# Phase-1 weight-splitting schedule: step table for the preparation units and ordering of their discarded PSUM output

A Trainium2 kernel in raw Bass, reviewed for correctness before it was run.

## The reference

~~~python
import numpy as np
import jax
import jax.numpy as jnp
def _softmax(x, axis=-1):
    return jax.nn.softmax(x, axis=axis)
def _gelu(x):
    return jax.nn.gelu(x, approximate=True)
def _silu(x):
    return jax.nn.silu(x)
def _sigmoid(x):
    return jax.nn.sigmoid(x)
def _layernorm(x, axis=-1, eps=1e-05):
    m = jnp.mean(x, axis=axis, keepdims=True)
    v = jnp.var(x, axis=axis, keepdims=True)
    return (x - m) / jnp.sqrt(v + eps)
def _scatter_add(tgt, idx, src, axis=0):
    return tgt.at[idx].add(src)
def _segment_sum(src, seg, n):
    return jax.ops.segment_sum(src, seg, n)
kernel_name = 'mk_adaln_ffn_d1_seqx_r4_e85548'
def setup_inputs(seed: int=0):
    np.random.seed(seed)
    _w = jnp.asarray
    def _rec_inputs():
        import jax
        import jax.numpy as jnp
        _rk = jax.random.key(seed)
        x = 7.971e-05 + 1 * jax.random.normal(jax.random.fold_in(_rk, 1), (16, 256, 256), jnp.float32)
        _lenS = 256 - jax.random.randint(jax.random.fold_in(_rk, 7), (16,), 0, max(1, 256 // 4) + 1, jnp.int32)
        _lenS2 = 256 - jax.random.randint(jax.random.fold_in(_rk, 8), (16,), 0, max(1, 256 // 4) + 1, jnp.int32)
        itok_B_0_6 = jax.random.randint(jax.random.fold_in(_rk, 11), (16,), 0, 7, jnp.int32)
        return (x, itok_B_0_6)
    x, itok_B_0_6 = _rec_inputs()
    def _L0_cond_setup():
        import jax, jax.numpy as jnp
        import numpy as np
        N_PROFILES = 8
        HIDDEN = 256
        BOTTLENECK = 128
        EPS = 1e-05
        key = jax.random.key(seed)
        ks = jax.random.split(key, 8)
        B, S, H, K, P = (16, 512, HIDDEN, BOTTLENECK, N_PROFILES)
        down_w = jax.random.normal(ks[0], (P, H, K), dtype=jnp.float32) * (1.0 / np.sqrt(H))
        down_b = jax.random.normal(ks[1], (P, K), dtype=jnp.float32) * 0.01
        up_w = jax.random.normal(ks[2], (P, K, H), dtype=jnp.float32) * (1.0 / np.sqrt(K))
        up_b = jax.random.normal(ks[3], (P, H), dtype=jnp.float32) * 0.01
        ln_g = jnp.ones((P, H), dtype=jnp.float32)
        ln_b = jnp.zeros((P, H), dtype=jnp.float32)
        hidden = jax.random.normal(ks[4], (B, S, H), dtype=jnp.float32)
        profile_ids = jax.random.randint(ks[5], (B,), 0, P)
        return {'hidden': hidden, 'profile_ids': profile_ids, 'down_w': down_w, 'down_b': down_b, 'up_w': up_w, 'up_b': up_b, 'ln_g': ln_g, 'ln_b': ln_b}
    _L0_cond_all = _L0_cond_setup()
    _L0_cond_in = {k: v for k, v in _L0_cond_all.items() if k in ('down_w', 'down_b', 'up_w', 'up_b', 'ln_g', 'ln_b')}
    del _L0_cond_all
    def _L0_ffn_setup():
        import jax, jax.numpy as jnp
        import numpy as np
        TOP_K = 2
        def _mlp(x, w1, b1, w2, b2):
            h = jax.nn.gelu(jnp.einsum('bsd,di->bsi', x, w1) + b1)
            return jnp.einsum('bsi,id->bsd', h, w2) + b2
        key = jax.random.key(seed)
        ks = jax.random.split(key, 8)
        B, S, D, I, E = (2, 512, 256, 1024, 8)
        s_in = 1.0 / np.sqrt(D)
        s_mid = 1.0 / np.sqrt(I)
        return {'x': jax.random.normal(ks[0], (B, S, D), jnp.float32), 'gate_w': jax.random.normal(ks[1], (D, E), jnp.float32) * s_in, 'gate_b': jnp.zeros((E,), jnp.float32), 'sh_w1': jax.random.normal(ks[2], (D, I), jnp.float32) * s_in, 'sh_b1': jnp.zeros((I,), jnp.float32), 'sh_w2': jax.random.normal(ks[3], (I, D), jnp.float32) * s_mid, 'sh_b2': jnp.zeros((D,), jnp.float32), 'ew1': jax.random.normal(ks[4], (E, D, I), jnp.float32) * s_in, 'eb1': jnp.zeros((E, I), jnp.float32), 'ew2': jax.random.normal(ks[5], (E, I, D), jnp.float32) * s_mid, 'eb2': jnp.zeros((E, D), jnp.float32)}
    _L0_ffn_all = _L0_ffn_setup()
    _L0_ffn_in = {k: v for k, v in _L0_ffn_all.items() if k in ('gate_w', 'gate_b', 'sh_w1', 'sh_b1', 'sh_w2', 'sh_b2', 'ew1', 'eb1', 'ew2', 'eb2')}
    del _L0_ffn_all
    return {'x': x, 'itok_B_0_6': itok_B_0_6, 'L0_cond_down_w': _L0_cond_in['down_w'], 'L0_cond_down_b': _L0_cond_in['down_b'], 'L0_cond_up_w': _L0_cond_in['up_w'], 'L0_cond_up_b': _L0_cond_in['up_b'], 'L0_cond_ln_g': _L0_cond_in['ln_g'], 'L0_cond_ln_b': _L0_cond_in['ln_b'], 'L0_ffn_gate_w': _L0_ffn_in['gate_w'], 'L0_ffn_gate_b': _L0_ffn_in['gate_b'], 'L0_ffn_sh_w1': _L0_ffn_in['sh_w1'], 'L0_ffn_sh_b1': _L0_ffn_in['sh_b1'], 'L0_ffn_sh_w2': _L0_ffn_in['sh_w2'], 'L0_ffn_sh_b2': _L0_ffn_in['sh_b2'], 'L0_ffn_ew1': _L0_ffn_in['ew1'], 'L0_ffn_eb1': _L0_ffn_in['eb1'], 'L0_ffn_ew2': _L0_ffn_in['ew2'], 'L0_ffn_eb2': _L0_ffn_in['eb2']}
def reference(x, itok_B_0_6, L0_cond_down_w, L0_cond_down_b, L0_cond_up_w, L0_cond_up_b, L0_cond_ln_g, L0_cond_ln_b, L0_ffn_gate_w, L0_ffn_gate_b, L0_ffn_sh_w1, L0_ffn_sh_b1, L0_ffn_sh_w2, L0_ffn_sh_b2, L0_ffn_ew1, L0_ffn_eb1, L0_ffn_ew2, L0_ffn_eb2):
    import jax
    import jax.numpy as jnp
    def _L0_cond_ref(hidden, profile_ids, down_w, down_b, up_w, up_b, ln_g, ln_b):
        import jax, jax.numpy as jnp
        import numpy as np
        N_PROFILES = 8
        HIDDEN = 256
        BOTTLENECK = 128
        EPS = 1e-05
        Wd = down_w[profile_ids]
        bd = down_b[profile_ids][:, None]
        Wu = up_w[profile_ids]
        bu = up_b[profile_ids][:, None]
        g = ln_g[profile_ids][:, None]
        b = ln_b[profile_ids][:, None]
        z = jax.nn.relu(jnp.einsum('bsh,bhk->bsk', hidden, Wd) + bd)
        y = hidden + jnp.einsum('bsk,bkh->bsh', z, Wu) + bu
        mu = jnp.mean(y, axis=-1, keepdims=True)
        var = jnp.mean(jnp.square(y - mu), axis=-1, keepdims=True)
        return (y - mu) * jax.lax.rsqrt(var + EPS) * g + b
    def _L0_ffn_ref(x, gate_w, gate_b, sh_w1, sh_b1, sh_w2, sh_b2, ew1, eb1, ew2, eb2):
        import jax, jax.numpy as jnp
        import numpy as np
        TOP_K = 2
        def _mlp(x, w1, b1, w2, b2):
            h = jax.nn.gelu(jnp.einsum('bsd,di->bsi', x, w1) + b1)
            return jnp.einsum('bsi,id->bsd', h, w2) + b2
        E = ew1.shape[0]
        router_probs = jax.nn.softmax(jnp.einsum('bsd,de->bse', x, gate_w) + gate_b, axis=-1)
        expert_values, expert_indices = jax.lax.top_k(router_probs, k=TOP_K)
        expert_values = expert_values / (jnp.sum(expert_values, axis=-1, keepdims=True) + 1e-09)
        h = jax.nn.gelu(jnp.einsum('bsd,edi->bsei', x, ew1) + eb1)
        all_outputs = jnp.einsum('bsei,eid->bsed', h, ew2) + eb2
        one_hot = jax.nn.one_hot(expert_indices, E, dtype=x.dtype)
        weights_E = (one_hot * expert_values[..., None]).sum(axis=2)
        moe_out = jnp.einsum('bse,bsed->bsd', weights_E, all_outputs)
        return x + _mlp(x, sh_w1, sh_b1, sh_w2, sh_b2) + moe_out
    x = x + _L0_ffn_ref(_L0_cond_ref(x, itok_B_0_6, L0_cond_down_w, L0_cond_down_b, L0_cond_up_w, L0_cond_up_b, L0_cond_ln_g, L0_cond_ln_b), L0_ffn_gate_w, L0_ffn_gate_b, L0_ffn_sh_w1, L0_ffn_sh_b1, L0_ffn_sh_w2, L0_ffn_sh_b2, L0_ffn_ew1, L0_ffn_eb1, L0_ffn_ew2, L0_ffn_eb2)
    return x
_drawn_inputs = setup_inputs
def setup_inputs(seed=0):
    import zlib
    import numpy as np
    out = dict(_drawn_inputs(seed))
    spreads = {'L0_cond_ln_g': (1.0, 0.2),
     'L0_cond_ln_b': (0.0, 0.1),
     'L0_ffn_gate_b': (0.0, 0.1),
     'L0_ffn_sh_b1': (0.0, 0.1),
     'L0_ffn_sh_b2': (0.0, 0.1),
     'L0_ffn_eb1': (0.0, 0.339),
     'L0_ffn_eb2': (0.0, 0.1)}
    factors = {'L0_cond_down_b': 3.595, 'L0_cond_up_b': 3.505}
    for name, (base, spread) in spreads.items():
        noise = np.random.default_rng([zlib.crc32(name.encode()), seed]).standard_normal(out[name].shape)
        drawn = base * np.exp(spread * noise) if base else spread * noise
        out[name] = jnp.asarray(drawn.astype(out[name].dtype))
    for name, factor in factors.items():
        out[name] = (out[name] * factor).astype(out[name].dtype)
    return out
~~~

## The kernel before

This version passed the check below.

Parts that the change does not touch are left out, as marked.

~~~python
import concourse.bass as bass
from concourse import mybir
from contextlib import ExitStack
F32 = mybir.dt.float32
F16 = mybir.dt.float16
I32 = mybir.dt.int32
U32 = mybir.dt.uint32
ALU = mybir.AluOpType
ACT = mybir.ActivationFunctionType
AX = mybir.AxisListType
ABSMAX = bass.bass_isa.ReduceOp.absmax
B, S, D = 16, 256, 256
NE, I = 8, 1024
P = 128
NT = B * S // P
TS = 256
NF = 2 * B * S // TS
NX = NF - 1 + NE
FULL = (2 * B * S - NE * (TS - 1)) // TS
SLOTS = NX * TS
EXPMASK = 0x7F800000
TINY = 1e-30
GR = 16
class Lane:
    def __init__(self, sem):
        self.sem, self.done, self.queue, self.passed = sem, 0, [], {}
    def wait(self, *tokens):
        for token in tokens:
            if token is None:
                continue
            sem, value = token
# ... lines 32 to 43 left out
        return (slot[0], slot[1])
    def play(self, eng):
        for step in self.queue:
            step(eng)
def adaln_moe(nc, x, ids, wpack, vecs, gnb, gate_w, gate_b, w1, w2, b1, b2, out):
    ctx = ExitStack()
    with ctx:
        def sb(name, shape, dt):
            return ctx.enter_context(nc.sbuf_tensor(name, shape, dt))
        def sem(name):
            return ctx.enter_context(nc.semaphore(name))
        def slot(name):
            return [sem(name), 0]
        xs_d = nc.dram_tensor("xs_sorted", (SLOTS, D), F32, kind="Internal").ap()
        ys_d = nc.dram_tensor("ys_sorted", (SLOTS, D), F32, kind="Internal").ap()
        ws_d = nc.dram_tensor("w_split", (NE, 2, P, 2 * 2048), F16, kind="Internal").ap()
        prm_d = nc.dram_tensor("prm", (NE, P, 16), F32, kind="Internal").ap()
        pe, act, dve, pool, sp = (Lane(sem(n)) for n in ("pe_n", "act_n", "dve_n", "pool_n", "sp_n"))
        acc = sb("acc", [P, NT, D], F32)
        xl = sb("xl", [P, NT, D], F32)
        xTh = sb("xTh", [P, B, 2 * TS], F16)
        xTl = sb("xTl", [P, B, 2 * TS], F16)
        wsh = sb("wsh", [P, 2, 2, 2048], F16)
        wreg = sb("wreg", [P, 8192], F32)
        stage01 = sb("stage01", [P, 2, 2048], F32)
        ereg = sb("ereg", [P, 4096], F32)
        hf = sb("hf", [P, 4, 512], F32)
        hh = sb("hh", [P, 2, 2048], F16)
        hl = sb("hl", [P, 2, 2048], F16)
        b2s = sb("b2s", [P, D], F32)
        prm = sb("prm_t", [P, 3, 16], F32)
        prms = sb("prms", [P, 16], F32)
        prmw = sb("prmw", [P, 2, 16], F32)
        Lt = sb("Lt", [P, NT * NE], F32)
        zT = sb("zT", [P, 2, D], F32)
        ident = sb("ident", [P, P], F32)
        tri = sb("tri", [P, P], F32)
        ones = sb("ones", [P, P], F32)
        gw = sb("gw", [P, 2, NE], F32)
        gb = sb("gb", [P, NE], F32)
        gnb_t = sb("gnb_t", [P, 32], F32)
        b1t = sb("b1t", [P, NE + 1, 8], F32)
        mxs = sb("mxs", [P, NE + 3], F32)
        mxa = sb("mxa", [P, NE + 3], F32)
        sm = sb("sm", [P, 32], F32)
        idt = sb("idt", [1, B], I32)
        etab = sb("etab", [1, NX + 1], I32)
        st = sb("st", [P, 3, 2, 6], F32)
        mv = sb("mv", [P, 3, 2, 2], F32)
        rs = sb("rs", [P, 3, 5, 2], F32)
        wt = sb("wt", [P, 2, NT], F32)
        pos = sb("pos", [P, 2, NT], I32)
        stage = [stage01[:, 0, :], stage01[:, 1, :], ereg[:, 0:2048], ereg[:, 2048:4096]]
        xg = ereg[:, 0:1024].rearrange("p (s j d) -> p s j d", s=2, j=2)
        xgh = ereg[:, 1024:1536].bitcast(F16).rearrange("p (s n) -> p s n", s=2)
        xgl = ereg[:, 1536:2048].bitcast(F16).rearrange("p (s n) -> p s n", s=2)
        yo = ereg[:, 2048:3072].rearrange("p (s j d) -> p s j d", s=2, j=2)
        b2t = ereg[:, 3072:3840].rearrange("p (s d) -> p s d", s=3)
        def views(at, width, n):
            return [wreg[:, a:a + width] for a in range(at, at + n * width, width)]
        wpk = views(0, 513, 3)
        xT = views(1540, 512, 2)
        yb = views(2564, 512, 3)
        xlT = wreg[:, 4100:4612]
        row = views(4612, 3 * D, 2)
        vec = views(6148, 2 * D, 3)
        rt = views(0, 256, 3)
        small = views(768, 1024, 1)[0]
        we = wreg[:, :].bitcast(F16).rearrange("p (s m h n) -> p s m h n", s=2, m=2, h=2)
        hf16 = hf[:, :, :].rearrange("p a b -> p (a b)").bitcast(F16).rearrange("p (h n) -> p h n", h=2)
        yg = xl[:, :, :].rearrange("p (r two) d -> p r two d", two=2)
        H = [ctx.enter_context(nc.psum_tensor(f"H{i}", [P, 512], F32)) for i in range(4)]
        Y = [ctx.enter_context(nc.psum_tensor(f"Y{i}", [P, 512], F32)) for i in range(2)]
        T = [ctx.enter_context(nc.psum_tensor(f"T{i}", [P, 512], F32)) for i in range(2)]
        PG = (H[3], H[2])
        d_small, d_ids, d_zero, d_sc = slot("d_small"), slot("d_ids"), slot("d_zero"), slot("d_sc")
        d_x = [slot(f"d_x{i}") for i in range(B)]
        d_wp = [slot(f"d_wp{i}") for i in range(3)]
        d_row = [slot(f"d_row{i}") for i in range(2)]
        d_st = [slot(f"d_st{i}") for i in range(4)]
        d_ws = [slot(f"d_ws{i}") for i in range(7)]
        d_pw = [slot(f"d_pw{i}") for i in range(2)]
        d_w1 = [slot(f"d_w1{i}") for i in range(2)]
        d_w2 = [slot(f"d_w2{i}") for i in range(2)]
        d_xg = [slot(f"d_xg{i}") for i in range(2)]
        d_pr = [slot(f"d_pr{i}") for i in range(3)]
        d_ys = [slot(f"d_ys{i}") for i in range(2)]
        d_g = [slot(f"d_g{i}") for i in range(GR)]
        d_out = slot("d_out")
        t_zero = dve.do(lambda e: e.memset(xl[:, 24:32, :], 0.0))
        dve.do(lambda e: e.memset(prmw[:, :, :], 0.0))
        zrows = xl[:, 24:32, :].rearrange("p a n -> p (a n)")
        xs_v = xs_d[FULL * TS:SLOTS, :].rearrange("(p a) d -> p (a d)", p=P)
        n0 = (NX - FULL) * TS * D // P
        clears = list(range(0, n0, 2048))
        t_xs0 = [None]
        def clear_rows():
            if clears:
                a = clears.pop(0)
                n = min(2048, n0 - a)
                act.wait(t_zero)
                t_xs0[0] = act.dma(d_zero, lambda e: e.dma_start(xs_v[:, a:a + n], zrows[:, 0:n]))
        t_ids = sp.dma(d_ids, lambda e: e.dma_start(idt[:, :], ids.rearrange("(a b) -> a b", a=1)))
        t_x = [None] * B
        def load_x(b):
            t_x[b] = sp.dma(d_x[b], lambda e: e.dma_start(
                acc[:, 2 * b:2 * b + 2, :], x[b].rearrange("(j p) d -> p j d", p=P)))
        t_wp, t_row = [None] * B, [None] * B
        free_wp, free_row = [None] * 3, [None] * 2
        def load_adapter(b):
            sp.wait(free_wp[b % 3])
            def make(e):
                r = e.value_load(idt[0:1, b:b + 1], min_val=0, max_val=NE - 1)
                return e.dma_start(wpk[b % 3], wpack[bass.ds(r, 1), :, :].rearrange("a p n -> p (a n)"))
            t_wp[b] = sp.dma(d_wp[b % 3], make)
        def load_row(b):
            sp.wait(free_row[b % 2])
            def make(e):
                r = e.value_load(idt[0:1, b:b + 1], min_val=0, max_val=NE - 1)
                return e.dma_start(row[b % 2][0:1, :], vecs[bass.ds(r, 1), :])
            t_row[b] = sp.dma(d_row[b % 2], make)
        t_stage = {}
        free_stage = [(), (), (), ()]
        units = [(NE, 0), (NE, 1)] + [(e, m) for e in range(NE) for m in range(2)]
        def load_stage(u, by=sp):
            ex, m = units[u]
            by.wait(*free_stage[u % 4])
            src = w1[ex].rearrange("(k p) n -> p k n", p=P) if m == 0 else w2[ex].rearrange("(k p) n -> p k n", p=P)
            dst = stage[u % 4].rearrange("p (k n) -> p k n", k=2 if m == 0 else 8)
            t_stage[u] = by.dma(d_st[u % 4], lambda e: e.dma_start(dst, src))
        load_x(0)
        sp.wait(t_ids)
        load_adapter(0)
        load_row(0)
        for dst, src in ((gnb_t[:, :], gnb.rearrange("t e (a c) -> (t e a) c", c=32)),
                         (b1t[:, :, :], b1),
                         (gw[:, :, :], gate_w.rearrange("(k p) e -> p k e", p=P)),
                         (gb[:, :], gate_b.rearrange("(a e) -> a e", a=1).broadcast_to([P, NE])),
                         (b2s[:, :], b2[NE:NE + 1, :].broadcast_to([P, D]))):
            t_small = sp.dma(d_small, lambda e, d=dst, s=src: e.dma_start(d, s, allow_slow_non_contiguous=True))
        load_x(1)
        load_adapter(1)
        load_row(1)
        load_adapter(2)
        load_stage(0, act)
        load_x(2)
        load_stage(1, act)
        for b in range(3, 6):
            load_x(b)
        t_m = pool.do(lambda e: e.memset(ident[:, :], 0.0))
        t_m = pool.do(lambda e: e.memset(ones[:, :], 1.0))
        pool.wait(t_m)
        t_id = pool.do(lambda e: e.affine_select(out=ident[:, :], in_=ident[:, :], compare_op=ALU.not_equal,
                                                 fill=1.0, base=0, pattern=[[-1, P]], channel_multiplier=1))
        t_tri = pool.do(lambda e: e.affine_select(out=tri[:, :], in_=ones[:, :], compare_op=ALU.is_gt,
                                                  fill=0.0, base=0, pattern=[[1, P]], channel_multiplier=-1))
        XS, XI, XM = sm[:, 0:1], sm[:, 1:2], sm[:, 2:3]
        HI_, TMP, WI, HB = sm[:, 3:4], sm[:, 4:5], sm[:, 5:6], sm[:, 6:7]
        def d1(make):
            t = dve.do(make)
            dve.wait(t)
            return t
        def weave(*chains):
            chains = [list(c) for c in chains]
            last = [None] * len(chains)
            while any(chains):
                for i, c in enumerate(chains):
                    if c:
                        dve.wait(last[i])
                        last[i] = c.pop(0)()
            return last
        def v(make):
            return lambda: dve.do(make)
        def pow2_chain(src, inverse, scale):
            return [v(lambda e: e.tensor_scalar(TMP.bitcast(I32), src.bitcast(I32), EXPMASK, None, ALU.bitwise_and)),
                    v(lambda e: e.tensor_scalar(inverse, TMP, TINY, 2.0 ** -14, ALU.max, ALU.mult)),
                    v(lambda e: e.reciprocal(scale, inverse))]
        def pow2(src, inverse, scale):
            t, = weave(pow2_chain(src, inverse, scale))
            dve.wait(t)
            return t
        dve.wait(t_small)
        dve.do(lambda e: e.tensor_reduce(mxs[:, 0:NE + 1], b1t[:, :, :], AX.X, ALU.max, apply_absolute_value=True))
        dve.do(lambda e: e.memset(mxs[:, NE + 1:NE + 3], 0.0))
        dve.wait((dve.sem, dve.done))
        dve.do(lambda e: e.tensor_reduce(mxs[0:64, NE + 1:NE + 2], gnb_t[0:64, :], AX.X, ALU.max,
                                         apply_absolute_value=True))
        t_mxs = dve.do(lambda e: e.tensor_reduce(mxs[64:128, NE + 2:NE + 3], gnb_t[64:128, :], AX.X, ALU.max,
                                                 apply_absolute_value=True))
        pool.wait(t_mxs)
        t_mxa = pool.do(lambda e: e.partition_all_reduce(mxa[:, :], mxs[:, :], P, ABSMAX))
        dve.wait(t_mxa)
        d1(lambda e: e.tensor_scalar(XM, mxa[:, NE + 1:NE + 2], 16.0, mxa[:, NE + 2:NE + 3], ALU.mult, ALU.add))
        XN = sm[:, 7:8]
        bound = sm[:, 24:32].rearrange("p (u q) -> p u q", q=4)
        d1(lambda e: e.tensor_scalar(XN, mxa[:, NE + 1:NE + 2], mxa[:, NE + 2:NE + 3], 256.0, ALU.add, ALU.mult))
        t_xs = pow2(XM, XI, XS)
        dve.do(lambda e: e.tensor_copy(prms[:, 0:8], b1t[:, NE, :]))
        t_lo, t_prmw = {}, {}
        phase1_over = []
        def unit_max(u):
            part = sm[:, 16 + 4 * (u % 2):20 + 4 * (u % 2)]
            if u >= U1:
                unit_out_free(u)
            act.wait(t_stage[u])
            t = None
            for q in range(4):
                to = H[1][:, :] if u < U1 else unit_dst(u)[:, 0, q * 512:(q + 1) * 512]
                if u < U1:
                    act.wait(t)
                t = act.do(lambda e, q=q, to=to: e.activation(to, stage[u % 4][:, q * 512:(q + 1) * 512],
                                                              ACT.Abs, accum_out=part[:, q:q + 1]))
            pool.wait(t)
            t_bound[u] = pool.do(lambda e: e.partition_all_reduce(bound[:, u % 2, :], part, P, ABSMAX))
        UNIT_STEP = [0, 2, 4, 6, 8, 10, 12, 14, 16, 17, 18, 19, 20]
        U1 = len(UNIT_STEP)
        def unit_out_free(u):
            if u >= U1:
                act.wait(*phase1_over)
            if u >= U1 + 4:
                act.wait(t_store[u - 4])
            elif 5 <= u < U1:
                act.wait(t_store[u - 3])
        def unit_dst(u):
            ex, m = units[u]
            if ex == NE:
                return wsh[:, m, :, :]
            if u < U1:
                return (hh[:, :, :], hl[:, :, :], hf16)[u % 3]
            return we[:, u % 4 // 2, u % 2, :, :]
        def unit_prm(u):
            ex, _ = units[u]
            return prms if ex == NE else prmw[:, ex % 2, :]
        def unit_scale(u):
            ex, m = units[u]
            pr = unit_prm(u)
            gm = sm[:, 8:9]
            scale = sm[:, 12 + u % 2:13 + u % 2]
            dve.wait(t_bound[u])
            if ex < NE and ex >= 2 and m == 0:
                dve.wait(t_pwst[ex - 2])
            steps = [v(lambda e: e.tensor_reduce(gm, bound[:, u % 2, :], AX.X, ALU.max))]
            if m == 0:
                if ex < NE:
                    steps.append(v(lambda e: e.tensor_copy(pr[:, 0:8], b1t[:, ex, :])))
                steps += pow2_chain(gm, WI, scale)
                steps += [v(lambda e: e.tensor_scalar(HB, gm, XN, mxa[:, ex:ex + 1], ALU.mult, ALU.add)),
                          v(lambda e: e.tensor_scalar(pr[:, 8:9], WI, XI, None, ALU.mult))]
                steps += pow2_chain(HB, HI_, pr[:, 9:10])
            else:
                steps += pow2_chain(gm, WI, scale)
                steps.append(v(lambda e: e.tensor_scalar(pr[:, 10:11], WI, HI_, None, ALU.mult)))
            done = steps[-1]
            def note():
                t_scale[u] = t_prmw[ex] = done()
                return t_scale[u]
            steps[-1] = note
            return steps
        def unit_high(u):
            hi = unit_dst(u)[:, 0, :]
            unit_out_free(u)
            act.wait(t_scale[u], t_stage[u])
            t_high[u] = act.do(lambda e: e.activation(hi, stage[u % 4], ACT.Copy, scale=sm[:, 12 + u % 2:13 + u % 2]))
        def unit_low(u):
            hi, lo = unit_dst(u)[:, 0, :], unit_dst(u)[:, 1, :]
            dve.wait(t_high[u])
            t_lo[u] = dve.do(lambda e: e.scalar_tensor_tensor(lo, stage[u % 4], sm[:, 12 + u % 2:13 + u % 2], hi,
                                                              ALU.mult, ALU.subtract))
            free_stage[u % 4] = (t_lo[u],)
            if u + 4 < len(units):
                load_stage(u + 4)
            if u >= 2:
                unit_store(u)
        t_store, t_pwst, t_bound, t_scale, t_high = {}, {}, {}, {}, {}
        def unit_store(u):
            ex, m = units[u]
            sp.wait(t_lo[u])
            t_store[u] = sp.dma(d_ws[4 + u % 3 if u < U1 else u % 4], lambda e: e.dma_start(
                ws_d[ex, m, :, :], unit_dst(u).rearrange("p h n -> p (h n)")))
            if m == 1:
                sp.wait(t_prmw[ex])
                t_pwst[ex] = sp.dma(d_pw[ex % 2], lambda e: e.dma_start(prm_d[ex, :, :], prmw[:, ex % 2, :]))
        def v3(a):
            return a.rearrange("p (i e) -> p i e", e=NE)
        L, MX = v3(Lt[:, :]), v3(wreg[:, 7684:7940])
        ixf = wreg[:, 7940:8004].rearrange("p (i q) -> p i q", q=2)
        ix8 = wreg[:, 8004:8036].rearrange("p (r i e) -> p r i e", r=2, e=8)
        MMf = wreg[:, 2048:2304]
        MM, M1, M2, EX, SC = (v3(wreg[:, a:a + 256]) for a in range(2048, 3328, 256))
        r_iota = sb("r_iota", [P, NE], F32)
        i_t = wreg[:, 8036:8036 + NX].bitcast(I32)
        carve = [0]
        def scratch(*shape, parts=P, dt=F32):
            n = 1
            for d_ in shape:
                n *= d_
            a = small[0:parts, carve[0]:carve[0] + n]
            carve[0] += n
            a = a if dt == F32 else a.bitcast(dt)
            return a if len(shape) == 1 else a.rearrange("p (a b) -> p a b", b=shape[1])
        r_iotat = scratch(NX, parts=1)
        rw = scratch(4, NT)
        ce = scratch(8, NE)
        ci = scratch(2, NE, dt=I32)
        posf = scratch(2, NT)
        ge = scratch(NX, NE, parts=1)
        ef = scratch(2, NX, parts=1)
        t = pool.do(lambda e: e.iota(i_t[:, :], pattern=[[1, NX]], base=0, channel_multiplier=0))
        dve.wait(t)
        d1(lambda e: e.tensor_copy(r_iota[:, :], i_t[:, 0:NE]))
        def bc(ap, shape):
            return ap.broadcast_to(shape)
        tk = {}
        def before(name, b):
            return None if b < 0 else tk[name, b]
        def p1_transpose(b):
            pe.wait(t_x[b], t_id)
            pe.wait(before("xT", b - 1))
            for j in range(2):
                for k in range(2):
                    f = pe.do if (j, k) == (1, 1) else pe.more
                    t = f(lambda e, j=j, k=k: e.transpose(T[0][:, k * 256 + j * P:k * 256 + (j + 1) * P],
                                                          acc[:, 2 * b + j, k * P:(k + 1) * P], ident[:, :]))
            tk["tx", b] = t
            act.wait(t, before("z", b - 2))
            tk["xT", b] = act.do(lambda e: e.activation(xT[b % 2], T[0][:, :], ACT.Copy))
        def p1_down(b):
            pe.wait(t_wp[b], tk["xT", b], before("zT", b - 1))
            for k in range(2):
                f = pe.do if k else pe.more
                t = f(lambda e, k=k: e.matmul(H[0][:, 0:256], wpk[b % 3][:, k * P:(k + 1) * P],
                                              xT[b % 2][:, k * 256:(k + 1) * 256], start=k == 0, stop=k == 1))
            tk["z", b] = t
            act.wait(t, before("yp", b - 2))
            tk["zT", b] = act.do(lambda e: e.activation(zT[:, b % 2, :], H[0][:, 0:256], ACT.Relu,
                                                        bias=wpk[b % 3][:, 512:513]))
        def p1_up(b):
            pe.wait(tk["zT", b], before("y", b - 2), t_id)
            for j in range(2):
                o = Y[b % 2][:, j * D:(j + 1) * D]
                f = pe.do if j else pe.more
                t = f(lambda e, j=j, o=o: e.matmul(o, zT[:, b % 2, j * P:(j + 1) * P], wpk[b % 3][:, 256:512],
                                                   start=True, stop=True))
            tk["yp", b] = free_wp[b % 3] = t
            dve.wait(t, tk["xb", b])
            tk["y", b] = d1(lambda e: e.tensor_tensor(yb[b % 3], Y[b % 2][:, :], yb[b % 3], ALU.add))
            for j in range(2):
                t = dve.do(lambda e, j=j: e.bn_stats(st[:, b % 3, j, :], yb[b % 3][:, j * D:(j + 1) * D]))
            dve.wait(t)
            for j in range(2):
                t = dve.do(lambda e, j=j: e.bn_aggr(mv[:, b % 3, j, :], st[:, b % 3, j, :]))
            dve.wait(t)
            r = rs[:, b % 3, :, :]
            tk["var", b] = dve.do(lambda e: e.tensor_scalar(r[:, 0, :], mv[:, b % 3, :, 1], 1e-5, None, ALU.add))
        def p1_tables(b):
            pool.wait(t_row[b], before("xl", b - 3), t_x[b], t_small)
            tk["vec", b] = pool.do(lambda e: e.partition_broadcast(vec[b % 3], row[b % 2][0:1, D:3 * D]))
            t = pool.do(lambda e: e.partition_broadcast(row[b % 2][:, 0:D], row[b % 2][0:1, 0:D]))
            pool.wait(t)
            a = acc[:, 2 * b:2 * b + 2, :]
            tk["xb", b] = free_row[b % 2] = pool.do(lambda e: e.tensor_tensor(
                yb[b % 3].rearrange("p (j d) -> p j d", j=2), a,
                row[b % 2][:, 0:D].unsqueeze(1).broadcast_to([P, 2, D]), ALU.add))
            pool.wait(tk["tx", b])
            tk["b2s", b] = pool.do(lambda e: e.tensor_tensor(
                a, a, b2s[:, :].unsqueeze(1).broadcast_to([P, 2, D]), ALU.add))
        def p1_sqrt(b):
            r = rs[:, b % 3, :, :]
            act.wait(tk["var", b])
            tk["sd", b] = act.do(lambda e: e.activation(r[:, 1, :], r[:, 0, :], ACT.Sqrt))
        def p1_norm(b):
            r = rs[:, b % 3, :, :]
            a = yb[b % 3]
            dve.wait(tk["sd", b])
            def centre():
                dve.wait(tk["vec", b])
                for j in range(2):
                    t = dve.do(lambda e, j=j: e.scalar_tensor_tensor(
                        a[:, j * D:(j + 1) * D], a[:, j * D:(j + 1) * D], mv[:, b % 3, j, 0:1],
                        vec[b % 3][:, 0:D], ALU.subtract, ALU.mult))
                return t
            def scaled():
                dve.wait(t_xs0[0] if b >= 12 else None)
                for j in range(2):
                    t = dve.do(lambda e, j=j: e.scalar_tensor_tensor(
                        xl[:, 2 * b + j, :], a[:, j * D:(j + 1) * D], r[:, 4, j:j + 1],
                        vec[b % 3][:, D:2 * D], ALU.mult, ALU.add))
                tk["xl", b] = t
                return t
            return [v(lambda e: e.reciprocal(r[:, 2, :], r[:, 1, :])),
                    v(lambda e: e.tensor_tensor(r[:, 3, :], r[:, 2, :], r[:, 2, :], ALU.mult)),
                    v(lambda e: e.tensor_tensor(r[:, 3, :], r[:, 3, :], r[:, 0, :], ALU.mult)),
                    v(lambda e: e.tensor_scalar(r[:, 3, :], r[:, 3, :], -0.5, 1.5, ALU.mult, ALU.add)),
                    v(lambda e: e.tensor_tensor(r[:, 4, :], r[:, 2, :], r[:, 3, :], ALU.mult)),
                    centre, scaled]
        def p1_acc(b):
            t = tk["xl", b]
            pool.wait(t, tk["b2s", b])
            tk["acc", b] = pool.do(lambda e: e.tensor_tensor(
                acc[:, 2 * b:2 * b + 2, :], acc[:, 2 * b:2 * b + 2, :], xl[:, 2 * b:2 * b + 2, :], ALU.add))
        def p1_split(b):
            pe.wait(tk["xl", b], before("xlT", b - 1))
            for j in range(2):
                for k in range(2):
                    f = pe.do if (j, k) == (1, 1) else pe.more
                    t = f(lambda e, j=j, k=k: e.transpose(T[1][:, k * 256 + j * P:k * 256 + (j + 1) * P],
                                                          xl[:, 2 * b + j, k * P:(k + 1) * P], ident[:, :]))
            act.wait(t, before("lg", b - 1), before("xlo", b - 1))
            tk["xlT", b] = act.do(lambda e: e.activation(xlT, T[1][:, :], ACT.Copy))
        def p1_high(b):
            act.wait(tk["xlT", b], t_xs)
            tk["xhi", b] = act.do(lambda e: e.activation(xTh[:, b, :], xlT, ACT.Copy, scale=XS))
        def p1_low(b):
            dve.wait(tk["xhi", b])
            tk["xlo", b] = dve.do(lambda e: e.scalar_tensor_tensor(xTl[:, b, :], xlT, XS, xTh[:, b, :],
# ... lines 459 to 473 left out
        def p1_top(b):
# ... lines 475 to 493 left out
            return [logits, largest, which, number]
        for s in range(max(B + 7, UNIT_STEP[-1] + 3)):
            scaling = [u for u in range(U1) if s == UNIT_STEP[u] + 1]
            weave(*[c(s - lag) for lag, c in ((7, p1_top), (4, p1_norm)) if 0 <= s - lag < B],
                  *[unit_scale(u) for u in scaling])
# ... lines 499 to 518 left out
            for u in range(U1):
                if s == UNIT_STEP[u] + 2:
                    unit_low(u)
            for u in range(U1):
                if s == UNIT_STEP[u]:
                    unit_max(u)
            for u in scaling:
                unit_high(u)
        phase1_over += [(l.sem, l.done) for l in (pe, act, pool, dve)]
        NS = 8
        tiles = [("s", b) for b in range(NS)] + [("e", t) for t in range(NX)] + [("s", b) for b in range(NS, B)]
        first_e, last_e = NS, NS + NX - 1
        K = {}
        def prior(name, k, *c):
            if k < 0 or (name in ("t", "xs", "ys") and tiles[k][0] == "s"):
                return None
            return K[(name, k) + c]
        hh_free = (t_store[U1 - 3], t_store[U1 - 2], t_store[U1 - 1])
        def operands(k):
            kind, n = tiles[k]
            if kind == "s":
                W = [[wsh[:, m, h, :] for h in range(2)] for m in range(2)]
                return xTh[:, n, :], xTl[:, n, :], W, prms, (tk["xlo", n], t_lo[0], t_lo[1], t_prmw[NE])
            W = [[we[:, k % 2, m, h, :] for h in range(2)] for m in range(2)]
# ... lines 543 to 559 left out
        def activate(k, between):
            kind, n = tiles[k]
            _, _, _, pr, ready = operands(k)
            for c in range(4):
# ... lines 564 to 578 left out
                else:
# ... lines 580 to 582 left out
                    t = dve.do(lambda e, c=c, dst=dst: e.tensor_scalar(hh[:, k % 2, dst], hf[:, c, :], pr[:, 9:10],
                                                                       None, ALU.mult))
                dve.wait(t)
                K["lo", k, c] = dve.do(lambda e, c=c, dst=dst: e.scalar_tensor_tensor(
# ... lines 587 to 616 left out
        weights = [exp_done,
                   v(lambda e: e.reciprocal(rw[:, 2, :], rw[:, 2, :])),
                   v(lambda e: e.tensor_tensor(rw[:, 1, :], rw[:, 1, :], rw[:, 2, :], ALU.mult)),
                   v(lambda e: e.tensor_tensor(rw[:, 3, :], rw[:, 2, :], rw[:, 1, :], ALU.add)),
                   v(lambda e: e.tensor_scalar(rw[:, 3, :], rw[:, 3, :], 1e-9, None, ALU.add)),
                   v(lambda e: e.reciprocal(rw[:, 3, :], rw[:, 3, :])),
                   v(lambda e: e.tensor_tensor(wt[:, 0, :], rw[:, 2, :], rw[:, 3, :], ALU.mult)),
# ... lines 624 to 636 left out
        count += [v(lambda e: e.tensor_copy(ci[:, 0, :], A[:, NT - 1, :])),
                  v(lambda e: e.tensor_scalar(ci[:, 1, :], ci[:, 0, :], 8, None, ALU.arith_shift_right)),
                  v(lambda e: e.tensor_copy(ce[:, 0, :], ci[:, 1, :]))]
        a, c = 0, 1
# ... lines 641 to 647 left out
        count += [v(lambda e: e.tensor_tensor(ce[:, 4, :], cum, ce[:, 0, :], ALU.subtract)),
                  v(lambda e: e.tensor_scalar(ce[:, 4, :], ce[:, 4, :], float(TS), None, ALU.mult)),
                  v(lambda e: e.tensor_scalar(ce[:, 5, :], ce[:, 0, :], float(TS), None, ALU.mult)),
                  v(lambda e: e.tensor_tensor(ce[:, 6, :], ce[:, 4, :], ce[:, 5, :], ALU.add)),
                  v(lambda e: e.tensor_scalar(ce[:, 7, :], r_iota[:, :], float(NF - 1), float(TS), ALU.add, ALU.mult)),
# ... lines 653 to 674 left out
        d1(lambda e: e.scalar_tensor_tensor(ef[:, 1, :], ef[:, 0, :], float(NE), ef[:, 0, :], ALU.is_lt, ALU.mult))
        d1(lambda e: e.tensor_scalar(ef[:, 1, NF:], r_iotat[:, NF:], 1.0 - NF, None, ALU.add))
        t_etab = d1(lambda e: e.tensor_copy(etab[:, 0:NX], ef[:, 1, :]))
        phase1_over += [t_etab, t_rank]
# ... lines 679 to 685 left out
        pass
        t_sc = [None]
        def scatter(n):
            for _ in range(n):
                if pool_scatter:
                    i, q = pool_scatter.pop(0)
                    t_sc[0] = pool.dma(d_sc, lambda e, i=i, q=q: e.indirect_dma_start(
                        xs_d, bass.IndirectOffsetOnAxis(pos[:, q, i:i + 1], 0), xl[:, i, :], None))
        def load_expert(k, what):
            kind, n = tiles[k]
# ... lines 696 to 771 left out
        PACE, LOW = 4, 4
# ... lines 773 to 786 left out
        G = {}
        def gather(i):
            r = i % GR
            pool.wait(K["ys", last_e], K["ys", last_e - 1], G.get(("o", i - GR)), t_sc[0])
            for q in range(2):
                G["g", i] = pool.dma(d_g[r], lambda e, q=q: e.indirect_dma_start(
                    yg[:, r, q, :], None, ys_d, bass.IndirectOffsetOnAxis(pos[:, q, i:i + 1], 0)))
        def finish(i):
            r = i % GR
# ... lines 796 to 806 left out
        for k in range(len(tiles) + 1):
            if k <= last:
                if k > 0:
                    gemm1(k)
                activate(k, prepass if k < first_e else (lambda step: None))
            if k == first_e - 1:
                assert len(t_lo) == len(units) and not pool_scatter
# ... lines 814 to 850 left out
def kernel(**inputs):
# ... lines 852 to 856 left out
    lay = {
        "x": g["x"],
        "ids": g["itok_B_0_6"],
        "wpack": np.concatenate([wd[:, 0:P, :], wd[:, P:2 * P, :], wu, g["L0_cond_down_b"][:, :, None]], axis=2),
        "vecs": np.concatenate([g["L0_cond_up_b"], g["L0_cond_ln_g"], g["L0_cond_ln_b"]], axis=1),
        "gnb": np.stack([g["L0_cond_ln_g"], g["L0_cond_ln_b"]]),
        "gate_w": g["L0_ffn_gate_w"],
        "gate_b": g["L0_ffn_gate_b"],
        "w1": np.concatenate([g["L0_ffn_ew1"], g["L0_ffn_sh_w1"][None]]),
        "w2": np.concatenate([g["L0_ffn_ew2"], g["L0_ffn_sh_w2"][None]]),
        "b1": np.concatenate([g["L0_ffn_eb1"], g["L0_ffn_sh_b1"][None]]).reshape(NE + 1, I // P, P).transpose(2, 0, 1),
        "b2": np.concatenate([g["L0_ffn_eb2"], g["L0_ffn_sh_b2"][None]]),
    }
    nc = bacc.Bacc("TRN2", target_bir_lowering=False, num_devices=1)
    arrays, args = {}, []
    for name, a in lay.items():
        arrays[f"in_{name}"] = np.ascontiguousarray(a)
        args.append(nc.dram_tensor(f"in_{name}", a.shape, mybir.dt.from_np(a.dtype), kind="ExternalInput").ap())
    args.append(nc.dram_tensor("out_y", (B, S, D), F32, kind="ExternalOutput").ap())
# ... lines 876 to 879 left out
~~~

## The change

The change starts the second shared-weight unit one step after the first and pulls every later phase-1 unit one step earlier. Expert 5's first matrix moves out of phase 1, so twelve units run there and six run in the phase-2 prepass. Units 0 and 1 now sit in adjacent steps, so the discarded output of the absolute-maximum pass in `H[1]` is chained across units through `t_junk`. The aim is to have the shared weights ready sooner and shorten the tail of phase 1.

~~~diff
--- before.py
+++ after.py
@@ -240,23 +240,23 @@
         t_xs = pow2(XM, XI, XS)
         dve.do(lambda e: e.tensor_copy(prms[:, 0:8], b1t[:, NE, :]))
         t_lo, t_prmw = {}, {}
         phase1_over = []
+        t_junk = [None]
         def unit_max(u):
             part = sm[:, 16 + 4 * (u % 2):20 + 4 * (u % 2)]
             if u >= U1:
                 unit_out_free(u)
             act.wait(t_stage[u])
-            t = None
             for q in range(4):
                 to = H[1][:, :] if u < U1 else unit_dst(u)[:, 0, q * 512:(q + 1) * 512]
                 if u < U1:
-                    act.wait(t)
-                t = act.do(lambda e, q=q, to=to: e.activation(to, stage[u % 4][:, q * 512:(q + 1) * 512],
+                    act.wait(t_junk[0])
+                t = t_junk[0] = act.do(lambda e, q=q, to=to: e.activation(to, stage[u % 4][:, q * 512:(q + 1) * 512],
                                                               ACT.Abs, accum_out=part[:, q:q + 1]))
             pool.wait(t)
             t_bound[u] = pool.do(lambda e: e.partition_all_reduce(bound[:, u % 2, :], part, P, ABSMAX))
-        UNIT_STEP = [0, 2, 4, 6, 8, 10, 12, 14, 16, 17, 18, 19, 20]
+        UNIT_STEP = [0, 1, 3, 5, 7, 9, 11, 13, 15, 16, 17, 18]
         U1 = len(UNIT_STEP)
         def unit_out_free(u):
             if u >= U1:
                 act.wait(*phase1_over)
~~~

## The check

The check is the build for the chip, then a run in the instruction-level simulator with its race detector on. The run must end, and the outputs must be finite and agree with the reference within bounds. The ways it can end:

A. it passes
B. a data race: two accesses to the same memory (SBUF, PSUM or DRAM) that nothing orders, a PSUM bank conflict among them
C. a semaphore race: a wait that different increments can meet, or an increment or clear that is not ordered with a wait and can change what the wait sees
D. deadlock or hang: instructions wait on each other for ever, whether the build finds the cycle, the simulator stops, or the run times out
E. NaN or inf turns up in an output or on the way
F. wrong values: finite, but they differ from the reference by more than the check allows
G. a read of memory that was never written or still holds another tile's data, or an access out of bounds
H. the build refuses the kernel: no space, an operand or instruction that the hardware rules do not allow, or a check of the builder such as low-precision accumulation
I. the chip stops the program with an error

## The review, before the run

The units are shared (u = 0, 1), then `u = 2 + 2*ex + m`. `U1` falls from 13 to 12, so phase 1 prepares the shared pair and experts 0 to 4. Units 12 to 17 (experts 5 to 7) go to the prepass.

**`H[1]` junk writes.** ACT writes the whole bank four times per unit and nobody reads it. Units 0 and 1 are now adjacent. `unit_high(0)`, whose wait on `t_scale[0]` would order the two units, is emitted after `unit_max(1)` in step 1. `act.wait(t_junk[0])` supplies the missing order, and the first trip passes `None`, which `wait` skips. The last junk write moves from step 20 to 18, so any order that held against the first PE use of `H[1]` still holds.

**`part`, `bound`, `scale` in `sm` (two slots by `u % 2`).** Reuse is by u+2, at least two steps later: 0→3, 1→5, 15→17, 16→18. `unit_high(u)` runs one step after `unit_max(u)` and waits on `t_scale[u]`, hence on `t_bound[u]`. ACT therefore cannot overwrite `part` before Pool has read it. Pool waits on that later ACT token before rewriting `bound`. `unit_low(u)` comes one step or more before `unit_scale(u+2)`. Safe.

**`gm`, `TMP`, `WI`, `HI_`, `HB`.** No step scales two units, since all the table's steps differ. Within a chain `weave` waits after each operation. Safe.

**Stage buffers.** `load_stage(u+4)` follows `t_lo[u]`, which follows `t_high[u]`. Unit 4 is loaded at step 2 and used at 7. Unit 5 is loaded at 3 and used at 9. Unit 11 is loaded at 15 and used at 18. Units 12 to 15 are loaded in steps 17 to 20. The loads of units 2 and 3 are in omitted lines. They must be emitted by steps 3 and 5, where 4 and 6 sufficed before.

**Split destinations and `d_ws`.** In phase 1 the buffers rotate by `u % 3` with `act.wait(t_store[u - 3])`. `hh_free` takes stores 9, 10 and 11, one per buffer. In phase 2, units 12 to 15 fill the four `we` quarters. Units 16 and 17 wait on stores 12 and 13 because `u >= U1 + 4` is now 16. `d_ws[0]` gains a second DMA (12, then 16), but store 16 cannot start before store 12 was waited for. No two DMAs overlap on one semaphore.

**`we` over phase-1 scratch.** The first prepass unit now writes `we[:, 0, 0]`, columns 0 to 2047 of `wreg`, which hold `rt` and `small`. Before, that quarter was first written by unit 16. `unit_out_free` waits on all of `phase1_over`, including `t_etab` and `t_rank`. The DVE count at `t_etab` covers all routing arithmetic before it, so the earlier write looks covered.

**`prmw`.** Unit 12 waits on `t_pwst[3]`, unit 14 on `t_pwst[4]`, unit 16 on `t_pwst[5]`. Each is emitted beforehand. `HI_` now stays inside one phase for expert 5.

**Deadlock.** Every token waited on belongs to an instruction emitted earlier, so in-order queues cannot form a cycle. The loop still has `max(23, 21) = 23` steps, so unit 11's low half at step 20 is reached.

**Numerics and shapes.** The same operations run on the same data. Unit 12's absolute-value junk goes into its own F16 high half and is then overwritten under `t_scale`. No value changes.

**Least trust: prepass capacity.** Six units must finish before `assert len(t_lo) == len(units) and not pool_scatter` at `k == first_e - 1`. Eight shared tiles with four column groups suggest 32 steps. At `PACE` 4 the last unit starts near step 20 and should end by about 24 to 28. That fits unless the omitted code delays the start by several steps, in which case the build stops.

Chances: A 81%, B 6%, C 2%, D 1%, E 1%, F 2%, G 1%, H 5%, I 1%.

Forecast: A

## The result

The version passed the check.

## An earlier try

An earlier version of this change failed with a data race:

~~~text
RaceCondition: Single-core race (core 0)
WRITE(H1) without proper synchronization with prior op WRITE(H1) which is Activation instruction #7, but this WRITE is only synchronized with Activation instructions through #6.
Prior Instruction I-3436 : ACT Activation wait:S[act_n]>=4 out=[dt.float32@H1_set:[[512, 128], [1, 512]], dt.float32@sm_set+19:[[32, 128], [1, 1]]] in=[dt.float32@stage01_set+1536:[[4096, 128], [1, 512]], 0, 1, 0] func=ActivationFunctionType.Abs  update:S[act_n]++1
Current Instruction I-3442 : ACT Activation wait:S[d_st1]>=16 out=[dt.float32@H1_set:[[512, 128], [1, 512]], dt.float32@sm_set+20:[[32, 128], [1, 1]]] in=[dt.float32@stage01_set+2048:[[4096, 128], [1, 512]], 0, 1, 0] func=ActivationFunctionType.Abs  update:S[act_n]++1
~~~

From that version to this one:

~~~diff
--- before.py
+++ after.py
@@ -235,29 +235,29 @@
         dve.wait(t_mxa)
         d1(lambda e: e.tensor_scalar(XM, mxa[:, NE + 1:NE + 2], 16.0, mxa[:, NE + 2:NE + 3], ALU.mult, ALU.add))
         XN = sm[:, 7:8]
         bound = sm[:, 24:32].rearrange("p (u q) -> p u q", q=4)
         d1(lambda e: e.tensor_scalar(XN, mxa[:, NE + 1:NE + 2], mxa[:, NE + 2:NE + 3], 256.0, ALU.add, ALU.mult))
         t_xs = pow2(XM, XI, XS)
         dve.do(lambda e: e.tensor_copy(prms[:, 0:8], b1t[:, NE, :]))
         t_lo, t_prmw = {}, {}
         phase1_over = []
+        t_junk = [None]
         def unit_max(u):
             part = sm[:, 16 + 4 * (u % 2):20 + 4 * (u % 2)]
             if u >= U1:
                 unit_out_free(u)
             act.wait(t_stage[u])
-            t = None
             for q in range(4):
                 to = H[1][:, :] if u < U1 else unit_dst(u)[:, 0, q * 512:(q + 1) * 512]
                 if u < U1:
-                    act.wait(t)
-                t = act.do(lambda e, q=q, to=to: e.activation(to, stage[u % 4][:, q * 512:(q + 1) * 512],
+                    act.wait(t_junk[0])
+                t = t_junk[0] = act.do(lambda e, q=q, to=to: e.activation(to, stage[u % 4][:, q * 512:(q + 1) * 512],
                                                               ACT.Abs, accum_out=part[:, q:q + 1]))
             pool.wait(t)
             t_bound[u] = pool.do(lambda e: e.partition_all_reduce(bound[:, u % 2, :], part, P, ABSMAX))
         UNIT_STEP = [0, 1, 3, 5, 7, 9, 11, 13, 15, 16, 17, 18]
         U1 = len(UNIT_STEP)
         def unit_out_free(u):
             if u >= U1:
                 act.wait(*phase1_over)
             if u >= U1 + 4:
~~~

## Which parts matter

Each of these was run through the same check:

- the change without its part at lines 249 to 249 (from `t = None`) of the kernel before: passed the check

## Why

The deciding place is the discarded output of the absolute-maximum pass. For every unit below `U1`, `unit_max` writes the whole bank `H[1][:, :]` four times on the Activation engine. No printed line reads those values, but each write still overlaps the one before it and has to be ordered after it.

The schedule change brings units 0 and 1 into adjacent steps. Within one step the loop emits `unit_max(u)` for the unit at that step, and only afterwards `unit_high(u)` for the units in `scaling`. So in step 1 the code runs `unit_max(1)` before `unit_high(0)`. The old table put unit 1 at step 2. There `unit_high(0)` had already waited on `t_scale[0]`, which follows `t_bound[0]`, which follows `pool.wait(t)` on unit 0's last quarter. That chain ordered the two units by accident of position.

The earlier try shows what the new table does alone. It kept `t = None` per unit, so the first quarter of each unit had no wait on the previous unit.

- The prior instruction writes its accumulator at `sm_set+19` and reads `stage01_set+1536`. With `part` starting at 16 + 4·(u % 2), that is unit 0, quarter 3.
- The current instruction writes `sm_set+20` and reads `stage01_set+2048` under `wait:S[d_st1]>=16`. That is stage slot 1 on its first load, so unit 1, quarter 0.
- Quarter 3 waits for `act_n>=4`, which covers quarter 2 and leaves quarter 3 itself uncovered. The report says the same: synchronized through #6, while the prior write is #7.

Program order on one engine was not accepted as an order between the two writes.

`act.wait(t_junk[0])` closes this. `t_junk` lives outside `unit_max`, and each quarter stores its token there, so quarter 0 of unit 1 waits for quarter 3 of unit 0. The first trip passes `None`, which `wait` skips. Apart from the dropped `t = None`, this chain was the only difference from the failing try, and it turned the race into a pass. A cell reset inside `unit_max` would bring the failing form back.

Dropping `t = None` is only tidying. `t` is assigned in the loop's first trip before anything reads it, and `pool.wait(t)` still sees the fourth quarter's token. The run that kept the line passed.

The remaining effects of the new table hold by count:

- `part`, `bound` and the scale column have two slots. Units u and u+2 are at least two steps apart (15 and 17, 16 and 18 are the closest). `unit_high(u)` runs one step after `unit_max(u)` and waits on `t_scale[u]`, so `part` and `bound` have been read by then. The scale column is still read by `unit_high(u)` and `unit_low(u)`, both emitted before `unit_scale(u + 2)`; `unit_low(u)` waits on `t_high[u]`, and `weave` waits on the chain's earlier operations, which come after `unit_low(u)`, before the column is rewritten.
- `gm`, `TMP`, `WI`, `HI_` and `HB` serve one unit per step, because all twelve entries of the table differ.
- The phase-1 buffers rotate by `u % 3` behind `act.wait(t_store[u - 3])`. With `U1` at 12, `hh_free` names stores 9, 10 and 11, one per buffer.
- The first prepass unit, now unit 12, writes `we[:, 0, 0]` over `rt` and `small`. `unit_out_free` waits on `phase1_over`, which includes `t_etab` and `t_rank`.
- Six units instead of five must finish in the prepass. The pass shows that `assert len(t_lo) == len(units) and not pool_scatter` held, though the pacing lines are left out.

Two things stay open. The old table already had adjacent steps from 16 to 20 without a cross-unit chain, and it passed. What ordered `H[1]` there depends on calls in omitted lines; waits for later phase-1 work on the Activation engine, such as `act.wait(tk["xlT", b], t_xs)`, could have done it. No run isolates which units need `t_junk` beyond 0 and 1.

## On a chip

The pass leaves open whether the new schedule is faster on a chip, since no timing is shown. The Trainium skill's PSUM page ties the collision error to two different engines on one bank and quadrant, or to two TensorE writes there from different row tiles of one tiling mode; the writes chained by `t_junk` all come from the Activation engine. The handover of `H[1]` to other engines at the phase boundary is in omitted lines, and no chip run is shown.

## The review in hindsight

The forecast was right, and the deciding step was "`unit_high(0)`, whose wait on `t_scale[0]` would order the two units, is emitted after `unit_max(1)` in step 1." That reads the emission order inside one loop step and names the accidental order that the new table removed. The review then closed the gap with `act.wait(t_junk[0])`. The earlier try's race report names exactly this pair of writes.

Its place of least trust, the prepass capacity, was a fair choice: six units must fit and the pacing lines are not printed. The run shows that they fit.

One gap in the review is that it did not ask why the old table's adjacent steps 16 to 20 had passed without a chain across units.

## What to carry to other kernels

When a schedule table is tightened, list every scratch target shared by consecutive units, including outputs that nobody reads. Find the wait that ordered them before, then check that it is still emitted between the two writes. Here the race detector reported a pair of same-engine writes that only program order separated, so a token kept inside one unit's loop was not enough; this version carries it across units.
